# A change to a kernel

A Trainium2 kernel in raw Bass. Each change is traced through the code before it is run; then its result is given, and at the end why.

## The inputs

From the reference program:

~~~python
kernel_name = 'mk_adj_preln_d2_adj_r2_7ee320'
~~~

The reference program's inputs, by name, type and shape:

~~~text
x: float32 [8192, 128]
adj: float32 [8192, 8192]
L0_gnn_W: float32 [128, 128]
L0_gnn_b: float32 [128]
L1_gnn_gcn_w: float32 [128, 128]
L1_gnn_gcn_b: float32 [128]
L1_gnn_ln_g: float32 [128]
L1_gnn_ln_b: float32 [128]
L1_gnn_w_in: float32 [128, 512]
L1_gnn_conv_w: float32 [256, 4]
L1_gnn_conv_b: float32 [256]
L1_gnn_w_xp: float32 [256, 40]
L1_gnn_w_dt: float32 [8, 256]
L1_gnn_b_dt: float32 [256]
L1_gnn_A_log: float32 [256, 16]
L1_gnn_D_skip: float32 [256]
L1_gnn_w_out: float32 [256, 128]
~~~

## The kernel

This version passes the check below. Parts that the changes do not touch are left out, as marked.

~~~python
import itertools
from contextlib import ExitStack
import concourse.bass as bass
from concourse import mybir
P = 128
N = 8192
F = 128
DI = 256
DS = 16
RANK = 8
HALVES = DI // P
STRIP = 1024
NS = N // STRIP
TPS = STRIP // P
BJ = 256
JT = BJ // P
NB = N // BJ
BPS = STRIP // BJ
BLOCK = JT * STRIP
MM = 512
RING = 7
RING_A = RING + 1
RING_C = 5
T = 512
NCH = N // T
ARENA = 25 * STRIP + T + 8
CPS = STRIP // T
CT = T // P
NBC = 2 * DS
RANKS = NBC
LOW = 2 * NBC
KP = LOW + NBC
KD = KP + RANK
CONV = 4
LN_EPS = 1e-5
DEG_EPS = 1e-9
HSB = 10
AHEAD = 12
KEPT = 1
DEGREE = 1
GCN, BIAS, STATS, AGGREGATE, NORMALISE = -24, -23, -22, -18, -17
TRANSPOSE, XZ, SILU, DBC, SPLIT = -13, -12, -8, -7, -6
DT, SOFTPLUS, WEIGHTED_U = -5, -4, -3
QSUM, NSUM = (9, 9, 9, 7), 6
LOAD_X1, SKIP, GATE, OUT, RESIDUAL, STORE = 22, 20, 21, 30, 31, 32
PJ = 2 * JT
S1B = 3
CSB = 3
SPARED = 3
F32 = mybir.dt.float32
F32R = mybir.dt.float32r
ALU = mybir.AluOpType
ACT = mybir.ActivationFunctionType
def pass_a_order(i):
    lower, upper = list(range(BPS * i)), list(range(BPS * (i + 1), NB))
    total, products = len(lower) + len(upper), len(lower)
    return [(lower if (n + 1) * products // total > n * products // total else upper).pop(0) for n in range(total)]
def chunk_at(g, stage):
    k, n = divmod(g - stage, DS)
    return k if n == 0 and 0 <= k < NCH else None
def build(nc, adj, x, w0t, b0, gcn_w, gcn_b, ln_g, ln_b, w_in, conv_rows, conv_b, w_x, w_dt, b_dt, a_log, d_skip,
          w_out, ident_in, out):
    x1_dram = nc.dram_tensor("x1_scratch", (P, N // P * F), F32, kind="Internal").ap()
    lower0_dram = nc.dram_tensor("lower0_scratch", (P, N), F32, kind="Internal").ap()
    c_dram = nc.dram_tensor("c_scratch", (NCH, DS * T), F32, kind="Internal").ap()
    upper1_dram = nc.dram_tensor("upper1_scratch", (P, N), F32, kind="Internal").ap()
    loads = [("A", i, s) for i in range(NS) for s in pass_a_order(i)]
    loads += [("B", i, s) for i in reversed(range(NS)) for s in reversed(range(BPS * (i + 1), NB))]
    pairs_of = {k: list(range((k // CPS + 1) * BPS // 2)) for k in range(NCH)}
    for k in (2, 3):
        pairs_of[k] = pairs_of[k][BPS // 2:] + pairs_of[k][:BPS // 2]
    loads += [("C", k, p) for k in (2, 3) for p in pairs_of[k][:BPS // 2]]
    loads += [("C", k, p) for k in (0, 1) for p in pairs_of[k]]
    loads += [("C", k, p) for k in (2, 3) for p in pairs_of[k][BPS // 2:]]
    loads += [("C", k, p) for k in range(4, NCH) for p in pairs_of[k]]
    load_at = {key: q for q, key in enumerate(loads)}
    slot_of, turn_of, last_in_slot = [], [], []
    for phase, _, _ in loads:
        slot = (slot_of[-1] + 1) % {"A": RING_A, "B": RING, "C": RING_C}[phase] if slot_of else 0
        earlier = [q for q, other in enumerate(slot_of) if other == slot]
        last_in_slot.append(earlier[-1] if earlier else None)
        turn_of.append(len(earlier) + 1)
        slot_of.append(slot)
    adds_at, blocks_at = {}, {}
    adds = blocks = 0
    for i in range(NS):
        for n, s in enumerate(pass_a_order(i)):
            adds += n > 0
            adds_at[load_at["A", i, s]] = adds + (n == 0)
            if s < BPS * i:
                blocks += 1
                blocks_at[load_at["A", i, s]] = blocks
        adds += BPS
    adds_per_strip = NB - 1
    assert adds == NS * adds_per_strip
    pieces_at = {}
    pieces = 0
    for q, (phase, i, _) in enumerate(loads):
        if phase == "B" and i < NS - 2:
            pieces += JT
            pieces_at[q] = pieces
        elif phase != "A":
            blocks += 1
            blocks_at[q] = blocks
    FIRST_SLOT, LAST_SLOT = GCN, DS * (NCH - 1) + STORE + 1
    slots = list(range(FIRST_SLOT - 1, LAST_SLOT))
    products = {g: [] for g in slots}
    units = {k: [(k, p, j) for p in pairs_of[k] for j in range(PJ)] for k in range(NCH)}
    ahead = BPS // 2 * PJ
    products[FIRST_SLOT - 1] = units[2][:ahead] + units[3][:ahead] + units[0]
    rest = units[1] + units[2][ahead:] + units[3][ahead:] + [unit for k in range(4, NCH) for unit in units[k]]
    handover = {0: FIRST_SLOT}
    end = DS * (NCH - 1) + GCN - 1
    n, due = 0, 0.0
    for g in range(FIRST_SLOT, end):
        due += (len(rest) - n - due) / (end - g) if g > DBC else n < len(units[1])
        while due >= 1 - 1e-6 and n < len(rest):
            k, p, j = rest[n]
            last = (p, j) == (pairs_of[k][-1], PJ - 1)
            if k > 3 and g < handover.get(k - 2, end) or last and g + 2 < DS * (k - S1B) + GCN + 6:
                break
            products[g].append(rest[n])
            n, due = n + 1, due - 1
            if last:
                handover[k] = g + 2
                assert g + 2 <= DS * k + GCN
    assert n == len(rest)
    block_end = {load_at["C", k, p]: g for g in slots for k, p, _ in products[g]}
    misc = []
    for g in range(FIRST_SLOT, LAST_SLOT):
        for stage, kinds in ((GCN, ["gcn"]), (OUT, ["out"]), (TRANSPOSE, ["tr"]), (XZ, ["xz0"]), (XZ + 1, ["xz1"]),
                             (XZ + 2, ["xz2"]), (XZ + 3, ["xz3"]), (DBC, ["dbc"]), (DT, ["dt0"]),
                             (DT + 1, ["dt1"])):
            k = chunk_at(g, stage)
            if k is not None:
                misc += [(kind, k) for kind in kinds]
    misc_at = {key: m for m, key in enumerate(misc)}
    with ExitStack() as ctx:
        def sb(name, shape, dt=F32):
            return ctx.enter_context(nc.sbuf_tensor(name, shape, dt))
        def sem(name):
            return ctx.enter_context(nc.semaphore(name))
        ring = sb("ring", [P, RING, BLOCK])
        diag_h1 = sb("diag_h1", [P, BPS * BLOCK])
        diag = diag_h1[:, :].rearrange("p (b c) -> p b c", b=BPS)
        h1 = diag_h1[:, 0:N]
        arena_offset = nc.sbuf_base
# ... lines 148 to 153 left out
        def work(cols):
            top[0] += cols
            assert top[0] <= ARENA
            return arena[:, top[0] - cols:top[0]]
        l0_sums = [work(STRIP) for _ in range(2)]
        xs = [work(STRIP) for _ in range(2)]
# ... lines 160 to 168 left out
        def work2(*dims):
            size = 1
            for d in dims:
                size *= d
            v = work(size)
            if len(dims) == 2:
                v = v.rearrange("p (a b) -> p a b", a=dims[0])
            return v
# ... lines 177 to 179 left out
        cv = work2(HALVES, T)
# ... lines 181 to 193 left out
        parts = [sb(f"parts{i}", [KD, T], F32R) for i in range(2)]
# ... lines 195 to 218 left out
        ps = ctx.enter_context(nc.psum_tensor("ps", [P, 8, MM], F32))
# ... lines 220 to 268 left out
        misc_free = sem("misc_free")
# ... lines 270 to 273 left out
        u_ready = sem("u_ready")
        sz_ready = sem("sz_ready")
        bc_high = sem("bc_high")
        c_copied = sem("c_copied")
        dt_ready = sem("dt_ready")
        w_ready = sem("w_ready")
# ... lines 280 to 295 left out
        NORM_C = 2 * NS
        block = ctx.enter_context(nc.Block())
        def tile_of(h, t):
            return h[:, t * F:(t + 1) * F]
        def rows(v, n):
            return v.rearrange("p (t f) -> p t f", t=n)
        def halves(v):
            return v.rearrange("p (h c) -> p h c", c=MM)
        def piece_of(blk, a):
            return blk.rearrange("p (c a m) -> p a c m", c=CPS, a=JT)[:, a]
        def slot_block(slot):
            return ring[:, slot, :] if slot < RING else eighth
        def misc_of(kind, k):
            return misc_ps
        def evacuated(eng, kind, k):
            eng.wait_ge(misc_free, misc_at[kind, k] + 1)
        QUADS = DS // 4
        QUAD_CHUNKS = NCH - SPARED
        def sums(k, n):
            if k < QUAD_CHUNKS:
                return QUADS * k + n // 4 + 1
            return QUADS * QUAD_CHUNKS + DS // 2 * (k - QUAD_CHUNKS) + n // 2 + 1
        weight_loads = [
            (ident[:, :], ident_in), (w0t_sb[:, :], w0t), (b0_sb[:, :], b0.to_broadcast([P, F])),
            (gw_sb[:, :], gcn_w), (gb_sb[:, :], gcn_b.to_broadcast([P, F])),
            (ln_sb[:, 0:1], ln_g), (ln_sb[:, 1:2], ln_b), (w_in_sb[:, :], w_in),
            (w_conv[:, :, :], conv_rows.to_broadcast([P, CONV * DI]).rearrange("p (k d) -> p k d", k=CONV)), (cols_sb[:, 0, :], conv_b), (cols_sb[:, 1, :], b_dt),
            (cols_sb[:, 2, :], d_skip), (a_sb[:, :, :], a_log), (wo_sb[:, :, :], w_out),
        ]
        weight_loads += [(wx_sb[:, :, r:r + NBC], w_x[:, :, RANK:RANK + NBC]) for r in (0, LOW)]
        for r in (RANKS, RANKS + RANK, KP):
            weight_loads += [(wx_sb[:, :, r:r + RANK], w_x[:, :, 0:RANK]), (wdt_sb[r:r + RANK, :], w_dt)]
        n_weights = len(weight_loads)
        @block.sync
        def _(sp):
            def load(q):
                _, i, s = loads[q]
                old = last_in_slot[q]
                if old is not None:
                    if old in adds_at:
                        sp.wait_ge(adds_done, adds_at[old])
                    if old in blocks_at:
                        sp.wait_ge(blocks_done, blocks_at[old])
                    if old in pieces_at:
                        sp.wait_ge(lo_ready, pieces_at[old])
                    sp.wait_ge(ring_in[slot_of[q]], 16 * (turn_of[q] - 1))
                if loads[q][0] == "C":
                    strip, c = divmod(i, CPS)
                    rows_in = adj[2 * s:2 * s + 2, strip, :, c * JT * T:(c + 1) * JT * T]
                    sp.dma_start(slot_block(slot_of[q]).rearrange("p (s a) -> p s a", s=2),
                                 rows_in.rearrange("s p a -> p s a")).then_inc(ring_in[slot_of[q]], 16)
                else:
                    sp.dma_start(slot_block(slot_of[q]), adj[s, i]).then_inc(ring_in[slot_of[q]], 16)
            for i in range(NS):
                for s in pass_a_order(i):
                    load(load_at["A", i, s])
                for b in range(BPS):
                    if i:
                        sp.wait_ge(adds_done, adds_per_strip * i)
                        sp.wait_ge(diag_done, i)
                        sp.wait_ge(diag_in[b], 16 * i)
                    sp.dma_start(diag[:, b, :], adj[BPS * i + b, i]).then_inc(diag_in[b], 16)
            first_c = load_at["C", 2, pairs_of[2][0]]
            for q in range(load_at["B", NS - 2, NB - 1], first_c):
                load(q)
            q = first_c
            for g in slots:
                pair = (g + 4) // 2
                if g % 2 == 0 and 0 <= pair < NCH * DS // 2:
                    k, n = divmod(2 * pair, DS)
                    if pair == 0:
                        sp.wait_ge(s1_ready, 2)
                    sp.wait_ge(c_out, 16 * (k + 1))
                    if pair >= CSB:
                        sp.wait_ge(mult_done, 2 * (pair - CSB) + 2)
                        sp.wait_ge(c_in[pair % CSB], 16 * (pair // CSB))
                    sp.dma_start(csb[pair % CSB], c_dram[k:k + 1, n * T:(n + 2) * T].rearrange("a (n t) -> a n t", n=2)
                                 .to_broadcast([P, 2, T])).then_inc(c_in[pair % CSB], 16)
                while q < len(loads) and block_end.get(last_in_slot[q], g) <= g:
                    load(q)
                    q += 1
            assert q == len(loads)
        @block.gpsimd
        def _(pool):
            nc.gpsimd.memset(wdt_sb[:, :], 0.0).then_inc(cleared, 1)
            nc.gpsimd.memset(wx_sb[:, :, RANKS:LOW], 0.0).then_inc(cleared, 1)
            nc.gpsimd.memset(ones[:, :], 1.0).then_inc(consts_done, 1)
            nc.gpsimd.memset(minus_half[:, :], -0.5).then_inc(consts_done, 1)
            nc.gpsimd.memset(state[:, :, :], 0.0).then_inc(consts_done, 1)
            pool_steps = itertools.count(1)
            def norm_scale(m, cols):
                pool.wait_ge(base_ready, m + 1)
                if m == 0:
                    pool.wait_ge(consts_done, 3)
                else:
                    pool.wait_ge(norm_ready, m)
                nc.gpsimd.tensor_scalar(nmr[:, 0:cols], mv[:, 0:cols, 0], -1.0, None, ALU.mult)
                nc.gpsimd.tensor_scalar(base[:, 0:cols], mv[:, 0:cols, 1], LN_EPS, None, ALU.add)\
                    .then_inc(pool_step, 1)
                pool.wait_ge(pool_step, next(pool_steps))
                nc.gpsimd.tensor_tensor(rstd[:, 0:cols], base[:, 0:cols], minus_half[:, 0:cols], ALU.pow)\
                    .then_inc(pow_done, 1)
                pool.wait_ge(pow_done, m + 1)
                nc.gpsimd.tensor_tensor(nmr[:, 0:cols], nmr[:, 0:cols], rstd[:, 0:cols], ALU.mult)\
                    .then_inc(norm_ready, 1)
            def degree_scale(m):
                pool.wait_ge(base_ready, m + 1)
                pool.wait_ge(consts_done, 3)
                pool.wait_ge(norm_ready, m)
                nc.gpsimd.tensor_tensor(rstd[:, :], base[:, :], minus_half[:, :], ALU.pow).then_inc(pow_done, 1)
            for i in range(NS):
                norm_scale(2 * i, TPS)
                degree_scale(2 * i + 1)
            for n in range(NS):
                norm_scale(2 * NS + n, TPS)
            for g in range(FIRST_SLOT, LAST_SLOT):
                k = chunk_at(g, AGGREGATE)
                if k is not None:
                    norm_scale(3 * NS + k, CT)
                k = chunk_at(g, WEIGHTED_U)
                if k is not None:
                    if k >= 2:
                        pool.wait_ge(dbu_done, DS * (k - 1))
                    pool.wait_ge(dt_ready, k + 1)
                    pool.wait_ge(u_ready, k + 1)
                    nc.gpsimd.tensor_tensor(w[k % 2], dt[k % 2], u[k % 2], ALU.mult).then_inc(w_ready, 1)
                k = chunk_at(g, GATE)
                if k is not None:
                    pool.wait_ge(y_free, HALVES * (k + 1))
                    pool.wait_ge(sz_ready, k + 1)
                    nc.gpsimd.tensor_tensor(yg, yg, sz[k % 2], ALU.mult).then_inc(yg_ready, 1)
                if 0 <= g < NCH * DS:
                    buf = hs[g % HSB]
                    pool.wait_ge(state_saved, g + 1)
                    pool.wait_ge(c_in[g // 2 % CSB], 16 * (g // (2 * CSB) + 1))
                    c_row = csb[g // 2 % CSB][:, g % 2:g % 2 + 1, :].to_broadcast([P, HALVES, T])
                    nc.gpsimd.tensor_tensor(buf, buf, c_row, ALU.mult).then_inc(mult_done, 1)
                    k, n = divmod(g, DS)
                    if k < QUAD_CHUNKS and n % 4 == 2 and n >= 6:
                        q = g // 4 - 1
                        pool.wait_ge(quad_in, 16 * (q - k + 1))
                        first, second = (hs[(4 * q + j) % HSB] for j in range(2))
                        nc.gpsimd.tensor_tensor(first, first, second, ALU.add).then_inc(quad_done, 1)
                    if k < QUAD_CHUNKS and n % 4 == 3 and n < DS - 4:
                        pool.wait_ge(mult_done, g + 1)
                        pool.dma_start(hs_pairs[(g // 2 - 1) % (HSB // 2)], hs_pairs[g // 2 % (HSB // 2)],
                                       accum_op=ALU.add).then_inc(quad_in, 16)
                    if k < QUAD_CHUNKS and n % 2 and n >= DS - 4:
                        pool.wait_ge(mult_done, g + 1)
                        even = hs[(g - 1) % HSB]
                        nc.gpsimd.tensor_tensor(even, even, buf, ALU.add).then_inc(pair_done, 1)
                        if n == DS - 1:
# ... lines 448 to 451 left out
        def _(dve):
            steps = [0]
            def step(ins):
                steps[0] += 1
                ins.then_inc(dve_step, 1)
                dve.wait_ge(dve_step, steps[0])
            powers = [0]
            def tile_stats(tiles, first=0):
                for t, v in enumerate(tiles, first):
                    ins = nc.vector.bn_stats(stats[:, t, :], v)
                return ins
            def norm_stats(tiles, taken=0):
                n = len(tiles)
                step(tile_stats(tiles[taken:], taken))
                aggregate(n)
            def aggregate(n):
                if powers[0]:
                    dve.wait_ge(norm_ready, powers[0])
                for t in range(n):
                    ins = nc.vector.bn_aggr(mv[:, t, :], stats[:, t, :])
                ins.then_inc(base_ready, 1)
                powers[0] += 1
            def constants():
# ... lines 475 to 480 left out
                nc.vector.tensor_tensor(l1_stage[ranks, 0:DI], wdt_sb[ranks, :], wdt_parts[ranks, :].bitcast(F32),
                                        ALU.subtract).then_inc(wdt_low, 1)
                nc.vector.tensor_tensor(w_conv[:, :, :], w_conv[:, :, :],
                                        w_in_sb[:, 0:DI].unsqueeze(1).to_broadcast([P, CONV, DI]), ALU.mult)\
# ... lines 485 to 487 left out
            def degree_base(i):
                dve.wait_ge(fold_done, i + 1)
                dve.wait_ge(normed, i + 1)
                powers[0] += 1
                nc.vector.tensor_scalar(base[:, :], ps_deg, DEG_EPS, None, ALU.add).then_inc(base_ready, 1)
            def scale_h0(i):
                dve.wait_ge(pow_done, powers[0])
                deg = dcol[:, i * TPS:(i + 1) * TPS]
                nc.vector.tensor_copy(deg, rstd[:, :]).then_inc(norm_ready, 1)
                dve.wait_ge(norm_ready, powers[0])
                hv = rows(h0[:, i * STRIP:(i + 1) * STRIP], TPS)
                nc.vector.tensor_tensor(hv, hv, deg.unsqueeze(2).to_broadcast([P, TPS, F]),
                                        ALU.mult).then_inc(h0_ready, 1)
            total_adds = 0
            for i in range(NS):
                order = [("ring", load_at["A", i, s]) for s in pass_a_order(i)] + [("diag", b) for b in range(BPS)]
                def arrived(where):
                    kind, q = where
                    if kind == "ring":
                        dve.wait_ge(ring_in[slot_of[q]], 16 * turn_of[q])
                        return slot_block(slot_of[q])
                    dve.wait_ge(diag_in[q], 16 * (i + 1))
                    return diag[:, q, :]
# ... lines 511 to 516 left out
                for n, where in enumerate(order[2:]):
# ... lines 518 to 521 left out
                    if n == 4:
                        if i == 1:
                            constants()
                        if i == 2:
                            dve.wait_ge(wdt_placed, 16)
                            nc.vector.tensor_copy(wdt_parts[:, :], wdt_sb[0:KD, :]).then_inc(wdt_ready, 1)
                        dve.wait_ge(xs_in[i % 2], 16 * (i // 2 + 1))
                        if i:
# ... lines 530 to 539 left out
            def low_part(r, q, a):
# ... lines 541 to 550 left out
                nc.vector.tensor_tensor(halves(adj_parts[:, buf, 1, :]), piece_of(slot_block(slot_of[q]), a),
                                        halves(adj_parts[:, buf, 0, :].bitcast(F32)), ALU.subtract).then_inc(lo_ready, 1)
            def complete(n, stage):
                i = NS - 1 - n
                if stage == 0 and n:
# ... lines 556 to 596 left out
            for g in range(FIRST_SLOT, LAST_SLOT):
                for k in range(NCH):
                    if handover[k] != g:
                        continue
                    dve.wait_ge(blocks_done, blocks_at[load_at["C", k, pairs_of[k][-1]]])
                    sums_in = acc_c[k % 2] if k >= 2 else y_ps[:, k, :]
                    if k < CPS:
# ... lines 604 to 606 left out
                    elif k < CPS * (NS - 1):
                        dve.wait_ge(l1_back[k % S1B], 16 * ((k - CPS) // S1B + 1))
                        nc.vector.tensor_tensor(s1[k % S1B], sums_in, s1[k % S1B], ALU.add).then_inc(s1_ready, 1)
                    else:
                        dve.wait_ge(misc_full, misc_at["gcn", k - S1B] + 1)
                        nc.vector.tensor_copy(s1[k % S1B], sums_in).then_inc(s1_ready, 1)
                if 0 <= g < NCH * DS:
                    k, n = divmod(g, DS)
                    if n == 0:
                        dve.wait_ge(w_ready, k + 1)
                    dve.wait_ge(b_ready, g + 1)
                    if g:
                        dve.wait_ge(scan_done, 2 * g - 1)
                    nc.vector.tensor_tensor(dbu_ps[g % 2], w[k % 2],
                                            b_ps[g % 2].unsqueeze(1).to_broadcast([P, HALVES, T]), ALU.mult)\
                        .then_inc(dbu_done, 1)
                k = chunk_at(g, BIAS)
                if k is not None:
                    dve.wait_ge(misc_full, misc_at["gcn", k] + 1)
                    if k:
                        dve.wait_ge(misc_full, misc_at["tr", k - 1] + 1)
                    nc.vector.tensor_tensor(gbuf, rows(misc_of("gcn", k), CT),
                                            gb_sb[:, :].unsqueeze(1).to_broadcast([P, CT, F]), ALU.add)\
                        .then_inc(misc_free, 1)
                for t in range(CT):
                    k = chunk_at(g, STATS + t)
                    if k is not None:
                        if t == 0:
                            dve.wait_ge(normed, NORM_C + k)
                            dve.wait_ge(relu_done, k + 1)
                        ins = nc.vector.bn_stats(stats[:, t, :], gbuf[:, t, :])
                        if t == CT - 1:
                            ins.then_inc(stats_done, 1)
                k = chunk_at(g, AGGREGATE)
                if k is not None:
                    dve.wait_ge(stats_done, k + 1)
                    aggregate(CT)
                k = chunk_at(g, SPLIT)
                if k is not None:
                    dve.wait_ge(bc_high, k + 1)
                    low = parts[k % 2][LOW:KD, :]
                    nc.vector.tensor_tensor(low, misc_of("dbc", k)[LOW:KD, :], low.bitcast(F32), ALU.subtract)\
                        .then_inc(misc_free, 1)
                for h in range(HALVES):
                    k = chunk_at(g, SKIP + h)
                    if k is None:
                        continue
                    if h == 0:
                        dve.wait_ge(nsum_done, sums(k, DS - 1))
                        if k:
                            dve.wait_ge(misc_full, misc_at["out", k - 1] + 1)
                    nc.vector.scalar_tensor_tensor(yg[:, h, :], u[k % 2][:, h, :], cols_sb[:, 2, h:h + 1],
                                                   y_ps[:, h, :], ALU.mult, ALU.add).then_inc(y_free, 1)
                k = chunk_at(g, RESIDUAL)
                if k is not None:
                    dve.wait_ge(misc_full, misc_at["out", k] + 1)
                    dve.wait_ge(x1t_in, 16 * (k + 1))
                    nc.vector.tensor_tensor(x1t, rows(misc_of("out", k), CT), x1t, ALU.add)\
                        .then_inc(misc_free, 1)
                if 0 <= g < NCH * DS:
                    k, n = divmod(g, DS)
                    dve.wait_ge(da_ready, g + 1)
                    if k:
                        dve.wait_ge(state_saved, g - DS + 1)
                    if g >= HSB:
                        k_old, n_old = divmod(g - HSB, DS)
                        if k_old < QUAD_CHUNKS and n_old % 4:
                            dve.wait_ge(quad_done, (g - HSB) // 4 + 1)
                        else:
                            dve.wait_ge(nsum_done, sums(k_old, n_old))
                    dve.wait_ge(dbu_done, g + 1)
                    for h in range(HALVES):
                        nc.vector.tensor_tensor_scan(hs[g % HSB][:, h, :], da[g % 3][:, h, :], dbu_ps[g % 2][:, h, :],
                                                     state[:, h, n:n + 1], ALU.mult, ALU.add).then_inc(scan_done, 1)
        @block.tensor
        def _(pe):
            def arrived(q):
                pe.wait_ge(ring_in[slot_of[q]], 16 * turn_of[q])
                return slot_block(slot_of[q])
            def product(acc, h, s, blk, start, stop):
                for a in range(JT):
                    for c in range(STRIP // MM):
                        last = nc.tensor.matmul(acc[:, c, :], tile_of(h, JT * s + a),
                                                blk[:, (c * JT + a) * MM:(c * JT + a + 1) * MM],
                                                start=start and a == 0, stop=stop and a == JT - 1)
                return last
            pe.wait_ge(consts_done, 3)
            def diagonal(i):
                pe.wait_ge(h0_ready, i + 1)
                for b in range(BPS):
                    pe.wait_ge(diag_in[b], 16 * (i + 1))
                    last = product(acc0[i % 2], h0, BPS * i + b, diag[:, b, :], i == 0 and b == 0, b == BPS - 1)
                last.then_inc(diag_done, 1)
            def fold(i):
                pe.wait_ge(rows_summed, i + 1)
                if i:
                    pe.wait_ge(h0_ready, i)
                for t in range(TPS):
                    col = t // CT * JT * MM + t % CT * P
                    last = nc.tensor.matmul(ps_deg[:, t:t + 1], rowacc[i % 2][:, col:col + P], ones[:, :],
                                            start=True, stop=True)
                last.then_inc(fold_done, 1)
            for i in range(NS):
                lower = [s for s in pass_a_order(i) if s < BPS * i]
                if i >= 2:
                    pe.wait_ge(part_ready, i - 1)
                kept = KEPT if i == NS - 1 else 0
                for n, s in enumerate(lower):
                    if n == min(AHEAD, len(lower) - BPS):
                        diagonal(i - 1)
                    if n == len(lower) - kept:
                        fold(i)
                    pe.wait_ge(h0_ready, s // BPS + 1)
                    product(acc0[i % 2], h0, s, arrived(load_at["A", i, s]), n == 0, False)\
                        .then_inc(blocks_done, 1)
# ... lines 722 to 724 left out
            def through_w(n, i):
                if n == 0:
                    pe.wait_ge(part_ready, NS)
                    src = l0_sums[i % 2]
                else:
                    pe.wait_ge(s0_ready, n)
                    pe.wait_ge(x1_ready, n)
                    src = s0
                for t in range(TPS):
                    last = nc.tensor.matmul(ps_w[:, t // CT, t % CT * F:(t % CT + 1) * F],
                                            src[:, t * P:(t + 1) * P], w0t_sb[:, :], start=True, stop=True)
                last.then_inc(w_done, 1)
# ... lines 737 to 748 left out
            def split_product(acc, r, a, layer, start, stop):
                buf, blk = r % 2, r // JT
                for adj_part, h_part in ((0, 0), (0, 1), (1, 0)):
                    if adj_part:
                        pe.wait_ge(lo_ready, r + 1)
                    for c in range(STRIP // MM):
                        last = nc.tensor.matmul(
                            acc[:, c, :], h_parts[:, blk % 2, layer, h_part, a * F:(a + 1) * F],
                            adj_parts[:, buf, adj_part, c * MM:(c + 1) * MM],
                            start=start and (adj_part, h_part) == (0, 0), stop=stop and adj_part == 1)
                return last
# ... lines 760 to 793 left out
            def use_misc(key):
                if misc_at[key]:
                    pe.wait_ge(misc_free, misc_at[key])
                return misc_ps
            c_products(products[FIRST_SLOT - 1])
            for g in range(FIRST_SLOT, LAST_SLOT):
# ... lines 800 to 807 left out
                for n in range(QUADS):
                    k = chunk_at(g, 4 * n + QSUM[n])
                    if k is not None and k < QUAD_CHUNKS:
                        pe.wait_ge(quad_done, QUADS * k + n + 1)
                        if n == 0 and k:
                            pe.wait_ge(y_free, HALVES * k)
# ... lines 814 to 818 left out
                if not odd and QUAD_CHUNKS * DS // 2 <= G < NCH * DS // 2:
# ... lines 820 to 823 left out
                    for j in range(2):
                        for h in range(HALVES):
                            last = nc.tensor.matmul(y_ps[:, h, :], ident[:, :], hs[(2 * G + j) % HSB][:, h, :],
                                                    start=pair == 0 and j == 0,
                                                    stop=pair == DS // 2 - 1 and j == 1)
                    last.then_inc(nsum_done, 1)
                k = chunk_at(g, GCN)
                if k is not None:
                    pe.wait_ge(s1_ready, k + 1)
                    m_ps = use_misc(("gcn", k))
                    for t in range(CT):
                        last = nc.tensor.matmul(m_ps[:, t * F:(t + 1) * F], s1[k % S1B][:, t * P:(t + 1) * P],
                                                gw_sb[:, :], start=True, stop=True)
                    last.then_inc(misc_full, 1)
                k = chunk_at(g, OUT)
                if k is not None:
                    pe.wait_ge(yg_ready, k + 1)
                    m_ps = use_misc(("out", k))
                    for t in range(CT):
                        for h in range(HALVES):
                            last = nc.tensor.matmul(m_ps[:, t * F:(t + 1) * F], yg[:, h, t * P:(t + 1) * P],
                                                    wo_sb[:, h, :], start=h == 0, stop=h == HALVES - 1)
                    last.then_inc(misc_full, 1)
                k = chunk_at(g, TRANSPOSE)
                if k is not None:
                    pe.wait_ge(normed, NORM_C + k + 1)
                    m_ps = use_misc(("tr", k))
                    for t in range(CT):
                        last = nc.tensor.transpose(m_ps[:, t * P:(t + 1) * P], gbuf[:, t, :], ident[:, :])
                    last.then_inc(misc_full, 1)
                for c in range(2 * HALVES):
                    k = chunk_at(g, XZ + c)
                    if k is not None:
                        evacuated(pe, "tr", k)
                        m_ps = use_misc((f"xz{c}", k))
                        if c < HALVES:
                            pe.wait_ge(halo_done, k + 1)
                            pe.wait_ge(w_conv_ready, 1)
                            for tap in range(CONV):
                                last = nc.tensor.matmul(m_ps, w_conv[:, tap, c * P:(c + 1) * P],
                                                        h_t[:, 1 + tap:1 + tap + T],
                                                        start=tap == 0, stop=tap == CONV - 1)
                        else:
                            last = nc.tensor.matmul(m_ps, w_in_sb[:, c * P:(c + 1) * P], h_t[:, CONV:CONV + T],
                                                    start=True, stop=True)
                        last.then_inc(misc_full, 1)
                k = chunk_at(g, DBC)
                if k is not None:
                    pe.wait_ge(u_ready, k + 1)
                    m_ps = use_misc(("dbc", k))
                    for h in range(HALVES):
                        last = nc.tensor.matmul(m_ps[0:KD, :], wx_sb[:, h, :], u[k % 2][:, h, :],
                                                start=h == 0, stop=h == HALVES - 1)
                    last.then_inc(misc_full, 1)
                for h in range(HALVES):
                    k = chunk_at(g, DT + h)
                    if k is not None:
                        pe.wait_ge(wdt_ready, 1)
                        evacuated(pe, "dbc", k)
                        pe.wait_ge(c_copied, k + 1)
                        m_ps = use_misc((f"dt{h}", k))
# ... lines 885 to 888 left out
        def _(act):
            def load_xs(n, i):
                act.dma_start(xs[n % 2], x[:, i * STRIP:(i + 1) * STRIP]).then_inc(xs_in[n % 2], 16)
# ... lines 892 to 896 left out
            def normalise(src, dst, n, func):
                for t in range(n):
                    last = nc.scalar.activation(dst[t], src[t], func, bias=nmr[:, t:t + 1], scale=rstd[:, t:t + 1])
                last.then_inc(normed, 1)
            act.wait_ge(weights_in, 16 * n_weights)
            nc.scalar.activation(a_sb[:, :, :], a_sb[:, :, :], ACT.Exp).then_inc(a_done, 1)
            def move_part(i):
                act.wait_ge(diag_done, i + 1)
                if i >= 2:
                    act.wait_ge(l0_out[i % 2], 16 * (i // 2))
                nc.scalar.activation(halves(l0_sums[i % 2]), acc0[i % 2], ACT.Copy).then_inc(part_ready, 1)
                if i < NS - 1:
                    act.wait_ge(part_ready, i + 1)
                    act.dma_start(lower0_dram[:, i * STRIP:(i + 1) * STRIP], l0_sums[i % 2])\
                        .then_inc(l0_out[i % 2], 16)
# ... lines 912 to 925 left out
            def load_l0(n):
                i = NS - 1 - n
                act.dma_start(l0_sums[i % 2], lower0_dram[:, i * STRIP:(i + 1) * STRIP]).then_inc(l0_back[i % 2], 16)
# ... lines 929 to 931 left out
            def high_part(r, q, a):
# ... lines 933 to 935 left out
                if a == 0:
                    s = loads[q][2]
                    for layer, h in enumerate((h0, h1)):
                        if layer:
                            act.wait_ge(normed, NS + NS - s // BPS)
                        nc.scalar.activation(h_parts[:, blk % 2, layer, 0, :], h[:, JT * s * F:JT * (s + 1) * F],
                                             ACT.Copy).then_inc(h_hi_ready, 1)
# ... lines 943 to 945 left out
            def layer1_input(n):
                i = NS - 1 - n
                act.wait_ge(norm_ready, 2 * NS + n + 1)
                if n == 0:
                    act.wait_ge(diag_done, NS)
                normalise([tile_of(x1[n % 2], t) for t in range(TPS)],
                          [tile_of(h1, i * TPS + t) for t in range(TPS)], TPS, ACT.Relu)
                act.dma_start(x1_dram[:, i * STRIP:(i + 1) * STRIP], x1[n % 2]).then_inc(x1_out[n % 2], 16)
                m = n + 2
                if m < NS:
                    load_xs(m, NS - 1 - m)
                    if n:
                        act.wait_ge(s0_ready, n)
                    else:
                        act.wait_ge(w_done, 1)
                    load_l0(m)
            def move_layer1(n, i):
                q = load_at["B", i, BPS * (i + 1)]
                if n:
                    act.wait_ge(pieces_done, pieces_at[q])
                else:
                    act.wait_ge(blocks_done, blocks_at[q])
                if n:
                    act.wait_ge(l1_out, 16 * n)
                nc.scalar.activation(halves(l1_stage), acc1, ACT.Copy).then_inc(l1_staged, 1)
                act.wait_ge(l1_staged, n + 1)
                act.dma_start(upper1_dram[:, i * STRIP:(i + 1) * STRIP], l1_stage).then_inc(l1_out, 16)
            layer1_input(0)
            r = 0
            for n, i in enumerate(reversed(range(NS - 2)), 1):
                strip_pieces = [(load_at["B", i, s], a) for s in reversed(range(BPS * (i + 1), NB)) for a in range(JT)]
                for m, (q, a) in enumerate(strip_pieces):
                    high_part(r, q, a)
                    r += 1
                    if m == (1 if n == 1 else 0):
                        move_layer1(n - 1, i + 1)
                    if m == 7:
                        layer1_input(n)
            move_layer1(NS - 2, 0)
            layer1_input(NS - 1)
            act.wait_ge(w_done, NS)
            act.wait_ge(normed, NORM_C)
            def evacuate(key, dst, **more):
                act.wait_ge(misc_full, misc_at[key] + 1)
                src = misc_of(*key)[0:dst.shape[0], :]
                nc.scalar.activation(dst, src, ACT.Identity if more else ACT.Copy, **more)\
                    .then_inc(misc_free, 1)
            for g in range(FIRST_SLOT, LAST_SLOT):
                if 1 <= g <= NCH * DS:
                    act.wait_ge(scan_done, 2 * g)
                    n = (g - 1) % DS
                    nc.scalar.activation(state[:, :, n:n + 1], hs[(g - 1) % HSB][:, :, T - 1:T], ACT.Copy)\
                        .then_inc(state_saved, 1)
                if 0 <= g + 2 < NCH * DS:
                    k, n = divmod(g + 2, DS)
                    if n == 0:
                        act.wait_ge(dt_ready, k + 1)
                    for h in range(HALVES):
                        last = nc.scalar.activation(da[(g + 2) % 3][:, h, :], dt[k % 2][:, h, :], ACT.Exp,
                                                    scale=a_sb[:, h, n:n + 1])
                    last.then_inc(da_ready, 1)
                if g == TRANSPOSE:
                    for b in range(2):
                        act.wait_ge(x1_out[b], 16 * NS // 2)
                    act.wait_ge(l1_out, 16 * (NS - 1))
                for k in range(CPS, CPS * (NS - 1)):
                    if max(handover[k] - 4, TRANSPOSE) == g:
                        if k >= S1B:
                            act.wait_ge(misc_full, misc_at["gcn", k - S1B] + 1)
                        act.dma_start(s1[k % S1B], upper1_dram[:, k * T:(k + 1) * T]).then_inc(l1_back[k % S1B], 16)
                k = chunk_at(g, LOAD_X1)
                if k is not None:
                    act.wait_ge(out_done, 16 * k)
                    act.dma_start(x1t, rows(x1_dram[:, k * T:(k + 1) * T], CT)).then_inc(x1t_in, 16)
                k = chunk_at(g, BIAS)
                if k is not None:
                    evacuated(act, "gcn", k)
                    nc.scalar.activation(gbuf, gbuf, ACT.Relu).then_inc(relu_done, 1)
                k = chunk_at(g, TRANSPOSE)
                if k is not None:
                    if k:
                        evacuated(act, "tr", k - 1)
                        nc.scalar.activation(h_t[:, 1:CONV], h_t[:, T + 1:T + CONV], ACT.Copy).then_inc(halo_done, 1)
                        act.wait_ge(halo_done, k + 1)
                    else:
                        nc.scalar.activation(h_t[:, 1:CONV], ident[:, 0:CONV - 1], ACT.Copy, scale=0.0)\
                            .then_inc(halo_done, 1)
                    evacuate(("tr", k), h_t[:, CONV:CONV + T], scale=ln_sb[:, 0:1], bias=ln_sb[:, 1:2])
                for c in range(2 * HALVES):
                    k = chunk_at(g, XZ + c)
                    if k is None:
                        continue
                    if c < HALVES:
                        evacuate((f"xz{c}", k), cv[:, c, :], bias=cols_sb[:, 0, c:c + 1], scale=1.0)
                    else:
                        if k >= 2:
                            act.wait_ge(yg_ready, k - 1)
                        evacuate((f"xz{c}", k), sz[k % 2][:, c - HALVES, :])
                k = chunk_at(g, SILU)
                if k is not None:
                    evacuated(act, "xz1", k)
                    nc.scalar.activation(u[k % 2], cv, ACT.Silu).then_inc(u_ready, 1)
                    evacuated(act, "xz3", k)
                    nc.scalar.activation(sz[k % 2], sz[k % 2], ACT.Silu).then_inc(sz_ready, 1)
                k = chunk_at(g, DBC)
                if k is not None:
                    act.wait_ge(misc_full, misc_at["dbc", k] + 1)
                    if k:
                        evacuated(act, "dbc", k - 1)
                        act.wait_ge(c_out, 16 * k)
                    nc.scalar.activation(parts[k % 2][:, :], misc_of("dbc", k)[0:KD, :], ACT.Copy).then_inc(bc_high, 1)
                    nc.scalar.activation(bcv[0:2 * DS, :], misc_of("dbc", k)[0:2 * DS, :], ACT.Copy)\
                        .then_inc(c_copied, 1)
                    act.wait_ge(c_copied, k + 1)
                    act.dma_start(c_dram[k:k + 1, :].rearrange("a (n t) -> (a n) t", n=DS), bcv[DS:2 * DS, :])\
                        .then_inc(c_out, 16)
                for h in range(HALVES):
                    k = chunk_at(g, DT + h)
                    if k is not None:
                        if k >= 2 and h == 0:
                            act.wait_ge(w_ready, k - 1)
                        evacuate((f"dt{h}", k), dt[k % 2][:, h, :], bias=cols_sb[:, 1, h:h + 1], scale=1.0)
                k = chunk_at(g, SOFTPLUS)
                if k is not None:
                    evacuated(act, "dt1", k)
                    nc.scalar.activation(dt[k % 2], dt[k % 2], ACT.Softplus).then_inc(dt_ready, 1)
                k = chunk_at(g, NORMALISE)
                if k is not None:
                    act.wait_ge(norm_ready, 3 * NS + k + 1)
                    g4 = [gbuf[:, t, :] for t in range(CT)]
                    normalise(g4, g4, CT, ACT.Identity)
                k = chunk_at(g, STORE)
                if k is not None:
                    evacuated(act, "out", k)
                    act.dma_start(rows(out[:, k * T:(k + 1) * T], CT), x1t).then_inc(out_done, 16)
            act.wait_ge(out_done, 16 * NCH)
def kernel(x, adj, L0_gnn_W, L0_gnn_b, L1_gnn_gcn_w, L1_gnn_gcn_b, L1_gnn_ln_g, L1_gnn_ln_b, L1_gnn_w_in,
           L1_gnn_conv_w, L1_gnn_conv_b, L1_gnn_w_xp, L1_gnn_w_dt, L1_gnn_b_dt, L1_gnn_A_log, L1_gnn_D_skip,
# ... lines 1084 to 1087 left out
    def by_halves(a):
        a = np.asarray(a)
        return a.reshape(HALVES, P, -1).transpose(1, 0, 2)
    def column(a):
        return np.asarray(a).reshape(P, 1)
# ... lines 1093 to 1114 left out
    for name, a in laid_out.items():
        arrays[name] = np.ascontiguousarray(a)
        args[name] = nc.dram_tensor(name, arrays[name].shape, F32, kind="ExternalInput").ap()
    out = nc.dram_tensor("out", (P, N), F32, kind="ExternalOutput").ap()
# ... lines 1119 to 1122 left out
~~~

## The check

Each version is built for the chip and then run in the instruction-level simulator with its race detector on. The run must end, and the outputs must be finite and agree with the reference within bounds. A version can fail by a data race, a semaphore race, a deadlock, NaN or inf, wrong values, a read of memory that it has not written, or a refusal by the build. The simulator fills memory that was never written with NaN and refuses most reads of bytes that still belong to an earlier tile. The race detector takes semaphore waits and drains, with what follows from them, as order. Queue order serves between TensorE's matmuls and transposes, except in the row-tile case below; on another engine it does not order a compute instruction's write after an earlier compute instruction's read, whatever the distance. It also counts as data races, when nothing orders them, two engines on one PSUM bank and 32-partition quadrant, reads included; two matmuls from different row tiles of one tiling mode into one bank and quadrant; and two Pool instructions in which different Q7 cores both read or both write the same 16 partitions, the cores being counted from each operand's start partition. A wait on an engine's compute instruction covers its earlier compute instructions. Most reads of SBUF or PSUM bytes last written under another tensor's name are refused, padding included.

## Change 1, to the kernel above

~~~diff
--- before.py
+++ after.py
@@ -20,7 +20,7 @@
 MM = 512
 RING = 7
 RING_A = RING + 1
-RING_C = 5
+RING_C = 4
 T = 512
 NCH = N // T
 ARENA = 25 * STRIP + T + 8
@@ -34,19 +34,20 @@
 CONV = 4
 LN_EPS = 1e-5
 DEG_EPS = 1e-9
-HSB = 10
+HSB = 12
 AHEAD = 12
 KEPT = 1
 DEGREE = 1
-GCN, BIAS, STATS, AGGREGATE, NORMALISE = -24, -23, -22, -18, -17
-TRANSPOSE, XZ, SILU, DBC, SPLIT = -13, -12, -8, -7, -6
+GCN, BIAS, STATS, AGGREGATE, NORMALISE = -26, -25, -23, -19, -18
+TRANSPOSE, XZ, SILU, DBC, SPLIT = -14, (-13, -11, -9, -8), -8, -7, -6
 DT, SOFTPLUS, WEIGHTED_U = -5, -4, -3
-QSUM, NSUM = (9, 9, 9, 7), 6
-LOAD_X1, SKIP, GATE, OUT, RESIDUAL, STORE = 22, 20, 21, 30, 31, 32
+QSUM, NSUM = (11, 11, 10, 8), 6
+LOAD_X1, SKIP, GATE, OUT, RESIDUAL, STORE = 22, 21, 22, 30, 32, 33
 PJ = 2 * JT
 S1B = 3
 CSB = 3
 SPARED = 3
+SLOT_US = 4.2
 F32 = mybir.dt.float32
 F32R = mybir.dt.float32r
 ALU = mybir.AluOpType
@@ -69,9 +70,9 @@
     pairs_of = {k: list(range((k // CPS + 1) * BPS // 2)) for k in range(NCH)}
     for k in (2, 3):
         pairs_of[k] = pairs_of[k][BPS // 2:] + pairs_of[k][:BPS // 2]
-    loads += [("C", k, p) for k in (2, 3) for p in pairs_of[k][:BPS // 2]]
+    loads += [("C", k, p) for k, n in ((2, BPS // 2), (3, 1)) for p in pairs_of[k][:n]]
     loads += [("C", k, p) for k in (0, 1) for p in pairs_of[k]]
-    loads += [("C", k, p) for k in (2, 3) for p in pairs_of[k][BPS // 2:]]
+    loads += [("C", k, p) for k, n in ((2, BPS // 2), (3, 1)) for p in pairs_of[k][n:]]
     loads += [("C", k, p) for k in range(4, NCH) for p in pairs_of[k]]
     load_at = {key: q for q, key in enumerate(loads)}
     slot_of, turn_of, last_in_slot = [], [], []
@@ -107,29 +108,40 @@
     products = {g: [] for g in slots}
     units = {k: [(k, p, j) for p in pairs_of[k] for j in range(PJ)] for k in range(NCH)}
     ahead = BPS // 2 * PJ
-    products[FIRST_SLOT - 1] = units[2][:ahead] + units[3][:ahead] + units[0]
-    rest = units[1] + units[2][ahead:] + units[3][ahead:] + [unit for k in range(4, NCH) for unit in units[k]]
+    products[FIRST_SLOT - 1] = units[2][:ahead] + units[3][:PJ] + units[0]
+    rest = units[1] + units[2][ahead:] + units[3][PJ:] + [unit for k in range(4, NCH) for unit in units[k]]
+    QUADS = DS // 4
+    def small_us(g):
+        us = 0.25
+        for stage, cost in ((GCN, 1.2), (TRANSPOSE, 0.5), (XZ[0], 3.7), (XZ[1], 3.7), (XZ[2], 1.1), (XZ[3], 1.1),
+                            (DBC, 2.0), (DT, 0.3), (DT + 1, 0.3), (OUT, 2.3)):
+            us += cost if chunk_at(g, stage) is not None else 0
+        return us + 1.75 * sum(chunk_at(g, DS // QUADS * n + QSUM[n]) is not None for n in range(QUADS))
     handover = {0: FIRST_SLOT}
-    end = DS * (NCH - 1) + GCN - 1
+    end = DS * (NCH - 1) + GCN - 2
     n, due = 0, 0.0
     for g in range(FIRST_SLOT, end):
-        due += (len(rest) - n - due) / (end - g) if g > DBC else n < len(units[1])
+        if g > DBC:
+            room = sum(max(SLOT_US - small_us(h), 0) for h in range(g, end))
+            due += (len(rest) - n - due) * max(SLOT_US - small_us(g), 0) / room
+        else:
+            due += n < len(units[1])
         while due >= 1 - 1e-6 and n < len(rest):
             k, p, j = rest[n]
             last = (p, j) == (pairs_of[k][-1], PJ - 1)
-            if k > 3 and g < handover.get(k - 2, end) or last and g + 2 < DS * (k - S1B) + GCN + 6:
+            if k > 3 and g < handover.get(k - 2, end) or last and g + 3 < DS * (k - S1B) + GCN + 6:
                 break
             products[g].append(rest[n])
             n, due = n + 1, due - 1
             if last:
-                handover[k] = g + 2
-                assert g + 2 <= DS * k + GCN
+                handover[k] = g + 3
+                assert g + 3 <= DS * k + GCN
     assert n == len(rest)
     block_end = {load_at["C", k, p]: g for g in slots for k, p, _ in products[g]}
     misc = []
     for g in range(FIRST_SLOT, LAST_SLOT):
-        for stage, kinds in ((GCN, ["gcn"]), (OUT, ["out"]), (TRANSPOSE, ["tr"]), (XZ, ["xz0"]), (XZ + 1, ["xz1"]),
-                             (XZ + 2, ["xz2"]), (XZ + 3, ["xz3"]), (DBC, ["dbc"]), (DT, ["dt0"]),
+        for stage, kinds in ((GCN, ["gcn"]), (OUT, ["out"]), (TRANSPOSE, ["tr"]), (XZ[0], ["xz0"]), (XZ[1], ["xz1"]),
+                             (XZ[2], ["xz2"]), (XZ[3], ["xz3"]), (DBC, ["dbc"]), (DT, ["dt0"]),
                              (DT + 1, ["dt1"])):
             k = chunk_at(g, stage)
             if k is not None:
@@ -309,7 +321,6 @@
             return misc_ps
         def evacuated(eng, kind, k):
             eng.wait_ge(misc_free, misc_at[kind, k] + 1)
-        QUADS = DS // 4
         QUAD_CHUNKS = NCH - SPARED
         def sums(k, n):
             if k < QUAD_CHUNKS:
@@ -413,7 +424,7 @@
                 if k is not None:
                     norm_scale(3 * NS + k, CT)
                 k = chunk_at(g, WEIGHTED_U)
-                if k is not None:
+                if k:
                     if k >= 2:
                         pool.wait_ge(dbu_done, DS * (k - 1))
                     pool.wait_ge(dt_ready, k + 1)
@@ -641,12 +652,6 @@
                 if k is not None:
                     dve.wait_ge(stats_done, k + 1)
                     aggregate(CT)
-                k = chunk_at(g, SPLIT)
-                if k is not None:
-                    dve.wait_ge(bc_high, k + 1)
-                    low = parts[k % 2][LOW:KD, :]
-                    nc.vector.tensor_tensor(low, misc_of("dbc", k)[LOW:KD, :], low.bitcast(F32), ALU.subtract)\
-                        .then_inc(misc_free, 1)
                 for h in range(HALVES):
                     k = chunk_at(g, SKIP + h)
                     if k is None:
@@ -678,6 +683,15 @@
                     for h in range(HALVES):
                         nc.vector.tensor_tensor_scan(hs[g % HSB][:, h, :], da[g % 3][:, h, :], dbu_ps[g % 2][:, h, :],
                                                      state[:, h, n:n + 1], ALU.mult, ALU.add).then_inc(scan_done, 1)
+                k = chunk_at(g, SPLIT)
+                if k is not None:
+                    dve.wait_ge(bc_high, k + 1)
+                    low = parts[k % 2][LOW:KD, :]
+                    nc.vector.tensor_tensor(low, misc_of("dbc", k)[LOW:KD, :], low.bitcast(F32), ALU.subtract)\
+                        .then_inc(misc_free, 1)
+                if chunk_at(g, WEIGHTED_U) == 0:
+                    dve.wait_ge(dt_ready, 1)
+                    nc.vector.tensor_tensor(w[0], dt[0], u[0], ALU.mult).then_inc(w_ready, 1)
         @block.tensor
         def _(pe):
             def arrived(q):
@@ -852,7 +866,7 @@
                         last = nc.tensor.transpose(m_ps[:, t * P:(t + 1) * P], gbuf[:, t, :], ident[:, :])
                     last.then_inc(misc_full, 1)
                 for c in range(2 * HALVES):
-                    k = chunk_at(g, XZ + c)
+                    k = chunk_at(g, XZ[c])
                     if k is not None:
                         evacuated(pe, "tr", k)
                         m_ps = use_misc((f"xz{c}", k))
@@ -979,7 +993,7 @@
                     r += 1
                     if m == (1 if n == 1 else 0):
                         move_layer1(n - 1, i + 1)
-                    if m == 7:
+                    if m == 9:
                         layer1_input(n)
             move_layer1(NS - 2, 0)
             layer1_input(NS - 1)
@@ -990,6 +1004,9 @@
                 src = misc_of(*key)[0:dst.shape[0], :]
                 nc.scalar.activation(dst, src, ACT.Identity if more else ACT.Copy, **more)\
                     .then_inc(misc_free, 1)
+            def silu_u(k):
+                evacuated(act, "xz1", k)
+                nc.scalar.activation(u[k % 2], cv, ACT.Silu).then_inc(u_ready, 1)
             for g in range(FIRST_SLOT, LAST_SLOT):
                 if 1 <= g <= NCH * DS:
                     act.wait_ge(scan_done, 2 * g)
@@ -1032,19 +1049,21 @@
                             .then_inc(halo_done, 1)
                     evacuate(("tr", k), h_t[:, CONV:CONV + T], scale=ln_sb[:, 0:1], bias=ln_sb[:, 1:2])
                 for c in range(2 * HALVES):
-                    k = chunk_at(g, XZ + c)
+                    k = chunk_at(g, XZ[c])
                     if k is None:
                         continue
                     if c < HALVES:
                         evacuate((f"xz{c}", k), cv[:, c, :], bias=cols_sb[:, 0, c:c + 1], scale=1.0)
+                        if (c, k) == (1, 0):
+                            silu_u(0)
                     else:
                         if k >= 2:
                             act.wait_ge(yg_ready, k - 1)
                         evacuate((f"xz{c}", k), sz[k % 2][:, c - HALVES, :])
                 k = chunk_at(g, SILU)
                 if k is not None:
-                    evacuated(act, "xz1", k)
-                    nc.scalar.activation(u[k % 2], cv, ACT.Silu).then_inc(u_ready, 1)
+                    if k:
+                        silu_u(k)
                     evacuated(act, "xz3", k)
                     nc.scalar.activation(sz[k % 2], sz[k % 2], ACT.Silu).then_inc(sz_ready, 1)
                 k = chunk_at(g, DBC)
~~~

### Trace

1. The hunks, in order.
- Constants: RING_C 5→4, HSB 10→12, GCN −24→−26, BIAS to SPLIT moved, XZ becomes a tuple (−13, −11, −9, −8), QSUM becomes (11, 11, 10, 8), SKIP/GATE/RESIDUAL/STORE shifted, SLOT_US added. These touch ring slots, `hs` buffers and slot timing.
- `loads` and `products`: chunk 3 has one pair ahead instead of two.
- Scheduler: `small_us` weights, `end` −1, handover `g + 3`; `misc` uses XZ[c].
- `QUADS` moves upward in the file.
- Pool: chunk 0's `w` removed (`if k:`).
- DVE: SPLIT moved after the scans; `w[0]` now computed by DVE, incrementing `w_ready`.
- PE: XZ[c].
- ACT: `if m == 7` becomes `if m == 9` before `layer1_input(n)`; `silu_u(0)` placed after xz1 of chunk 0; XZ[c]; SILU for k > 0.
Partly unseen: `c_products`, `complete`, `high_part`, `low_part`, `constants`, `kernel`, and the layout of `hs`.

2. Do loads and consumption keep one order? Loads: 2a, 2b, 3a, 0a, 0b, then 1a, 1b, 2c, 2d, 3b, 3c, 3d, then k ≥ 4. Products: `units[2][:8] + units[3][:4] + units[0]`, then `rest` = units[1], units[2][8:], units[3][4:], k ≥ 4. With PJ = 4 units per pair they match. At g = −27 the SP can issue 2a to 2d, because the fourth-earlier load of each is either from an earlier phase or has block_end −27; 3b waits for 1a, which ends at slot −23. Each load waits only for an older block, so this closes.

3. Do the scheduler's asserts hold? `rest` has 8 + 8 + 12 + 528 = 556 units. units[1] runs one per slot, −26 to −19, so handover[1] = −16, within 16 − 26 = −10. From g = −6 to 211, 548 units are left, about 2.5 per slot. Chunk 14 must end by slot 195: about 40 units' worth of room lies after it, against 64 units of chunk 15, so it does. Chunk 13 must end by 179: about 468 supplied, 420 needed. The last slot, 211, is 3 mod 16 with `small_us` 0.25 + 3.7 = 3.95, so `room` is 0.25 and the division is defined; the remainder is issued there. `n == len(rest)` can hold.

4. Does the `misc` order still match PE? Mod 16 the stages are tr 2, xz0 3, xz1 5, gcn 6, xz2 7, xz3 8, dbc 9, dt 11 and 12, out 14. No two share a slot, and PE visits slots in the same order. At slot 7, xz2 waits for gcn's release by BIAS, also slot 7 on DVE. BIAS needs `misc_full` of gcn from slot 6 and tr of k−1 from four slots before that. Closed.

5. Does `w_ready`, now raised by two engines, race? DVE's increment for chunk 0 comes at g = −3. Its own wait `dve.wait_ge(w_ready, k + 1)` at g = 0 wants 1. Pool's first increment is at slot 13, after Pool's `pool.wait_ge(state_saved, g + 1)` of slot 0, which needs ACT's `scan_done` wait, hence DVE's slot 0 beyond that wait. The increments are ordered. DVE waits for `dt_ready` 1; `u[0]` was written earlier on ACT, and a wait on an engine's compute instruction covers its earlier compute instructions. Closed.

6. Is `hs` reuse safe at 12 buffers? Quads are done on Pool at slots 6, 10, 14 and 15, and summed on PE at 11, 15, 18 and 20. The buffer of n = 0 is rewritten at slot 12 after the `nsum_done` of slot 11; n = 4 at 16 after 15; n = 8 at 20 after 18; n = 12 at 24 after 20. The pair index modulo 6 stays aligned, since 12 is a multiple of 4. One ring slot freed is 2048 columns, two `hs` buffers of 1024; the layout lines are left out.

7. Is `u[k % 2]` overwritten too early? SKIP of chunk k−2 falls at 16k − 11 and 16k − 10, GATE at 16k − 10. ACT waits `yg_ready` ≥ k − 1 at XZ[2], 16k − 9, before `silu_u(k)` at 16k − 8. Closed. SPLIT after the scans: the scan at g = 16k − 6 needs `da` from ACT slot 16k − 8, not SPLIT; PE's dt0 comes one slot later. No cycle.

8. Now `if m == 9: layer1_input(n)`. The loop is `for n, i in enumerate(reversed(range(NS - 2)), 1)` with NS = 8, so the first trip is n = 1, i = 5. `strip_pieces` runs s over `reversed(range(BPS * (i + 1), NB))` = 31 down to 24, with a = 0, 1 for each. That is 16 pieces: m = 0 to 7 cover s = 31 to 28 (strip 7), and m = 8 is s = 27, a = 0.

9. What does `high_part` need at m = 8? Its printed lines: `if a == 0:`, `s = loads[q][2]`, then for layer 1 `act.wait_ge(normed, NS + NS - s // BPS)`. For s = 27, 27 // 4 = 6, so the wait is `normed` ≥ 10. For s = 31 to 28 it is 9.

10. Who supplies `normed` = 10? Only `normalise` on ACT increments it, once per call. The first layer gives 8: `NORM_C = 2 * NS` is waited for after all eight `layer1_input` calls, and chunk 0's STATS also starts from NORM_C, so layer 1 accounts for 8 of the 16. `layer1_input(0)`, before the loop, brings it to 9. The tenth is `layer1_input(1)`, which writes h1's strip 6 (i = NS − 1 − 1), exactly what the wait guards.

11. Could that call already have run? In the earlier version it ran after `high_part` of m = 7, before m = 8. In the changed code ACT enters `high_part` of m = 8 before reaching the call at m = 9. The wait stands ahead of its own supplier in ACT's stream, and no other engine raises `normed`. The omitted lines 933–935 precede this wait and cannot remove it. ACT stops there for ever.

12. Do others hit this? For n = 2 the range is s = 31 to 20: m = 8 asks 10, m = 16 asks 11, the latter after m = 9, so only the first trip is bad. One trip suffices. PE and DVE then starve: no further high part arrives, `blocks_done` and `lo_ready` stop, and the SP waits on ring slots.

13. Weighing: the schedule, `misc` order, `w_ready`, `hs` and `u` questions close on the printed lines; the `hs` layout and its space stay unseen. The self-wait of step 11 holds on every schedule and comes before any slot of the scan phase. The forecast is a deadlock on ACT at `normed` ≥ 10, in strip n = 1, piece m = 8.

Verdict before the run: it deadlocks (chance of passing: 3 in 100).

### Result

The version deadlocked.

~~~text
DeadlockException: Deadlock detected!
simulate(): machine quiescent with 19 timeline(s) still parked — deadlock:
  core 0 I-15999: parked on SemWait { wait: SyncWait { sync_type: semaphore, id: 131, ant_name: Some("normed"), wait_mode: sem_ge_imm, wait_value: Some(10), wait_reg: None }, receive_overhead_ns: 8 }
  core 0 I-2332: parked on SemWait { wait: SyncWait { sync_type: semaphore, id: 127, ant_name: Some("base_ready"), wait_mode: sem_ge_imm, wait_value: Some(19), wait_reg: None }, receive_overhead_ns: 8 }
  core 0 I-4705: parked on SemWait { wait: SyncWait { sync_type: semaphore, id: 151, ant_name: Some("h_hi_ready"), wait_mode: sem_ge_imm, wait_value: Some(10), wait_reg: None }, receive_overhead_ns: 7 }
[cut]
~~~

## Trying a fix

Steps 8 to 11 found it: `normed` 10 is ACT's wait at n = 1, m = 8, ahead of `layer1_input(1)`. Pool's `base_ready` 19 belongs to n = 2. The rest is cut. A repair must call at m = 7 for n = 1; later trips can keep 9.

~~~diff
--- before.py
+++ after.py
@@ -994,5 +994,5 @@
                     if m == (1 if n == 1 else 0):
                         move_layer1(n - 1, i + 1)
-                    if m == 9:
+                    if m == (7 if n == 1 else 9):
                         layer1_input(n)
             move_layer1(NS - 2, 0)
~~~

At n = 1 the call again precedes m = 8, so `normed` reaches 10 in time. For n of 2 or more, strip 7 - n is first needed at m = 8n, at least 16, after m = 9. Pool's wait for 19 shows that n = 1's statistics arrived without piece 8's high part. The risks are left-out guards in `complete` for later trips, and a hidden second fault in the scan schedule or the unseen `hs` layout. Chance of passing: 77 in 100.

The patched version passed the check.

The run confirms that the call before piece 8 of the first trip cures the fault; the patched version was not run on a chip. It undoes the later call on that trip only and adds no wait. Later trips keep 9, and the pass covers their left-out guards in `complete` within the check. That a repair must call at m = 7 was too strict: for this wait any call before piece 8 serves, if its statistics can arrive by then, and for calls before m = 7 that rests on left-out lines of `complete`. Nor is all the rest cut: the third printed line, `h_hi_ready` 10, fits as well. By the printed increments, s = 31 to 28 give eight and layer 0 of s = 27 the ninth, and the tenth stands behind ACT's parked wait.

## Why change 1 failed

The deciding rule comes from the code: a wait must not precede its only supplier in one engine's stream. Before the change, `if m == 7:` put the call, on the first trip, just ahead of the first piece that needs its strip, and that protected the wait. The Trainium skill's PSUM page calls ScalarE's queue strict FIFO, so a chip would hang too (not run).

The trace in hindsight. The forecast before the run was right, and steps 8 to 11 decided it.

One detail is false: step 1 says BIAS to SPLIT moved, but the constants SILU, DBC and SPLIT keep −8, −7 and −6. Nothing in the forecast rests on it, and steps 4 and 7 use the right values.

Step 6 rested partly on left-out lines for the `hs` layout, and steps 10 and 11 on lines not printed for the first layer's `normed` count and the start of `high_part`; the parked value 10 bears the latter out. The failing run stopped before the slot phase. The patched version differs from the failing one only in the call's position on the first trip, so its pass settles the doubts on the schedule, `w_ready`, `hs` space and `u` reuse for the check.

To carry over. When a call that raises a semaphore is moved later within one engine's stream, compute every wait on that semaphore that it now follows, on the first trip especially, where the fewest earlier increments exist.
